# A change to a kernel

A Trainium2 kernel in Tile for eight cores. Each change is traced through the code before it is run; then its result is given, and at the end why.

## The inputs

From the reference program:

~~~python
kernel_name = 'mk_adj_ffn_d2_adj_r2_7ddf5a'
~~~

The reference program's inputs, by name, type and shape, before any split over the cores:

~~~text
x: bfloat16 [3327, 256]
adj: bfloat16 [3327, 3327]
L0_gnn_weight: bfloat16 [256, 256]
L0_gnn_bias: bfloat16 [256]
L0_gnn_node_w: bfloat16 [256, 1]
L0_gnn_edge_w: bfloat16 [256, 256]
L0_ffn_Wg: bfloat16 [256, 8]
L0_ffn_bg: bfloat16 [8]
L0_ffn_W1: bfloat16 [8, 256, 512]
L0_ffn_W3: bfloat16 [8, 256, 512]
L0_ffn_W2: bfloat16 [8, 512, 256]
L1_gnn_W: bfloat16 [256, 256]
L1_gnn_b: bfloat16 [256]
L1_ffn_gate_w: bfloat16 [8, 256]
L1_ffn_w1: bfloat16 [8, 1024, 256]
L1_ffn_b1: bfloat16 [8, 1024]
L1_ffn_w2: bfloat16 [8, 256, 1024]
L1_ffn_b2: bfloat16 [8, 256]
~~~

## The kernel

This version passes the check below.

~~~python
import concourse.bass as bass
import concourse.tile as tile
from concourse import mybir
ALU = mybir.AluOpType
ACT = mybir.ActivationFunctionType
AX = mybir.AxisListType
BF = mybir.dt.bfloat16
F32 = mybir.dt.float32
N = 3327
T = 416
D = 256
R = 8
MT = [128, 128, 128, 32]
NEG = -9000000000000000.0
GROUPS = [list(range(8))]
def input_shard_spec():
    ax = ("core_a", "core_b", "hbm")
    return {
        "L1_ffn_w1": (ax, None, None),
        "L1_ffn_w2": (ax, None, None),
    }
def kernel(tc, ins, outs):
    nc = tc.nc
    out = outs[0]
    because = "rank index is below 8"
    sp_pid = nc.sync.partition_id()
    sp_start = nc.s_assert_within(nc.sync.snap(sp_pid * T), 0, 2912, skip_runtime_bounds_check_because=because)
    sp_last = nc.s_assert_within(nc.sync.snap(sp_pid * T + (T - 1) - sp_pid // 7), 415, N - 1, skip_runtime_bounds_check_because=because)
    ac_pid = nc.scalar.partition_id()
    ac_start = nc.s_assert_within(nc.scalar.snap(ac_pid * T), 0, 2912, skip_runtime_bounds_check_because=because)
    ac_last = nc.s_assert_within(nc.scalar.snap(ac_pid * T + (T - 1) - ac_pid // 7), 415, N - 1, skip_runtime_bounds_check_because=because)
    from contextlib import ExitStack
    with ExitStack() as st:
        cpool = st.enter_context(tc.sbuf_pool(name="const", bufs=1))
        wk = st.enter_context(tc.sbuf_pool(name="work", bufs=2))
        dram = st.enter_context(tc.tile_pool(name="dram", bufs=1, space=bass.MemoryType.DRAM))
        xb = cpool.tile([128, 4, D], BF, name="xb")
        nc.sync.dma_start(out=xb[:, 0:3, :], in_=ins["x"][bass.ds(sp_start, 384), :].rearrange("(g p) d -> p g d", p=128))
        nc.sync.dma_start(out=xb[:31, 3, :], in_=ins["x"][bass.ds(sp_start + 384, 31), :])
        nc.sync.dma_start(out=xb[31:32, 3, :], in_=ins["x"][bass.ds(sp_last, 1), :])
        ew = cpool.tile([128, 2, D], BF, name="ew")
        nc.scalar.dma_start(out=ew[:], in_=ins["L0_gnn_edge_w"][:].rearrange("(k p) c -> p k c", p=128))
        gw = cpool.tile([128, 2, D], BF, name="gw")
        nc.scalar.dma_start(out=gw[:], in_=ins["L0_gnn_weight"][:].rearrange("(k p) c -> p k c", p=128))
        nw = cpool.tile([128, D], BF, name="nw")
        nc.scalar.dma_start(out=nw[:], in_=ins["L0_gnn_node_w"][:].rearrange("d o -> (o d)").partition_broadcast(128))
        bias0 = cpool.tile([128, D], BF, name="bias0")
        nc.scalar.dma_start(out=bias0[:], in_=ins["L0_gnn_bias"][:].partition_broadcast(128))
        w1n = cpool.tile([128, 2, D], BF, name="w1n")
        nc.scalar.dma_start(out=w1n[:], in_=ins["L1_gnn_W"][:].rearrange("(k p) c -> p k c", p=128))
        bias1 = cpool.tile([128, D], BF, name="bias1")
        nc.scalar.dma_start(out=bias1[:], in_=ins["L1_gnn_b"][:].partition_broadcast(128))
        wg = cpool.tile([128, 2, 8], BF, name="wg")
        nc.scalar.dma_start(out=wg[:], in_=ins["L0_ffn_Wg"][:].rearrange("(k p) e -> p k e", p=128))
        bg = cpool.tile([128, 8], BF, name="bg")
        nc.scalar.dma_start(out=bg[:], in_=ins["L0_ffn_bg"][:].partition_broadcast(128))
        gwn = cpool.tile([8, D], BF, name="gwn")
        nc.scalar.dma_start(out=gwn[:], in_=ins["L1_ffn_gate_w"][:])
        b1n = cpool.tile([64, 128], BF, name="b1n")
        nc.scalar.dma_start(out=b1n[:], in_=ins["L1_ffn_b1"][:].rearrange("e (m p) -> (e m) p", p=128))
        b2n = cpool.tile([8, D], BF, name="b2n")
        nc.scalar.dma_start(out=b2n[:], in_=ins["L1_ffn_b2"][:])
        ident = cpool.tile([128, 128], BF, name="ident")
        nc.gpsimd.memset(ident[:], 1.0)
        nc.gpsimd.affine_select(ident[:], ident[:], pattern=[[-1, 128]], compare_op=ALU.is_equal, fill=0.0, base=0, channel_multiplier=1)
        identf = cpool.tile([128, 128], F32, name="identf")
        nc.gpsimd.memset(identf[:], 1.0)
        nc.gpsimd.affine_select(identf[:], identf[:], pattern=[[-1, 128]], compare_op=ALU.is_equal, fill=0.0, base=0, channel_multiplier=1)
        onesf = cpool.tile([128, 128], F32, name="onesf")
        nc.gpsimd.memset(onesf[:], 1.0)
        nhalf = cpool.tile([128, 4], F32, name="nhalf")
        nc.gpsimd.memset(nhalf[:], -0.5)
        x = cpool.tile([128, 4, D], F32, name="x")
        xn = cpool.tile([128, 4, D], BF, name="xn")
        xnT = cpool.tile([128, 2, T], BF, name="xnT")
        adjT = cpool.tile([128, 26, T], BF, name="adjT")
        w0 = cpool.tile([128, 8, 3072], BF, name="w0")
        adj_src = ins["adj"]
        def ln_stats(src):
            mv = wk.tile([128, 4, 2], F32, name="mv")
            nc.gpsimd.memset(mv[:], 1.0)
            for g in range(4):
                m = MT[g]
                s6 = wk.tile([128, 6], F32, name="s6")
                nc.vector.bn_stats(s6[:m, :], src[:m, g, :])
                nc.vector.bn_aggr(mv[:m, g, :], s6[:m, :])
            rstd = wk.tile([128, 4], F32, name="rstd")
            nc.vector.tensor_scalar_add(rstd[:], mv[:, :, 1], 1e-5)
            nc.gpsimd.tensor_tensor(rstd[:], rstd[:], nhalf[:], ALU.pow)
            return mv, rstd
        def ln_apply(dst, src, mv, rstd):
            for g in range(4):
                m = MT[g]
                nc.vector.tensor_scalar(dst[:m, g, :], src[:m, g, :], mv[:m, g, 0:1], rstd[:m, g:g + 1], ALU.subtract, ALU.mult)
        def transpose_x(psp):
            for k in range(2):
                pt = psp.tile([128, 512], BF, name="pt")
                for g in range(4):
                    m = MT[g]
                    nc.tensor.transpose(pt[:, g * 128:g * 128 + m], xn[:m, g, k * 128:(k + 1) * 128], ident[:m, :m])
                nc.vector.tensor_copy(xnT[:, k, :], pt[:, :T])
        with ExitStack() as s2:
            ap = s2.enter_context(tc.sbuf_pool(name="att", bufs=1))
            sp = s2.enter_context(tc.sbuf_pool(name="att2", bufs=2))
            psT = s2.enter_context(tc.psum_pool(name="psT", bufs=2))
            psS = s2.enter_context(tc.psum_pool(name="psS", bufs=4))
            psO = s2.enter_context(tc.psum_pool(name="psO", bufs=2))
            adj = ap.tile([128, 4, N + 1], BF, name="adj")
            nc.vector.memset(adj[:, :, N:N + 1], 0.0)
            for g in range(4):
                m = MT[g]
                eng, stt = (nc.sync, sp_start) if g % 2 == 0 else (nc.scalar, ac_start)
                if g == 3:
                    m = 31
                    eng.dma_start(out=adj[31:32, g, :N], in_=adj_src[bass.ds(ac_last, 1), :])
                eng.dma_start(out=adj[:m, g, :N], in_=adj_src[bass.ds(stt + g * 128, m), :])
            wn = sp.tile([128, 4096], BF, name="wn", tag="S")
            nc.sync.dma_start(out=wn[:, 0:2048].rearrange("p (m d) -> p m d", m=8), in_=ins["L1_ffn_w1"][:].rearrange("o (m p) d -> p (o m) d", p=128))
            nc.scalar.dma_start(out=wn[:, 2048:4096].rearrange("p (k h) -> p k h", k=2), in_=ins["L1_ffn_w2"][:].rearrange("o (k p) h -> p (o k) h", p=128))
            mv, rstd = ln_stats(xb)
            xnf = sp.tile([128, 4, D], F32, name="xnf", tag="P")
            ln_apply(xnf, xb, mv, rstd)
            for g in range(4):
                m = MT[g]
                nc.vector.tensor_copy(xn[:m, g, :], xnf[:m, g, :])
                nc.vector.tensor_tensor(x[:m, g, :], xb[:m, g, :], bias0[:m, :], ALU.add)
            nl = ap.tile([128, 4], F32, name="nl")
            nc.gpsimd.memset(nl[:], -1e30)
            for g in range(4):
                m = MT[g]
                junk = wk.tile([128, D], F32, name="junk", bufs=1)
                nc.vector.scalar_tensor_tensor(junk[:m, :], xnf[:m, g, :], 1.0, nw[:m, :], ALU.mult, ALU.mult, accum_out=nl[:m, g:g + 1])
            transpose_x(psT)
            snd = ap.tile([128, 1600], BF, name="snd")
            srem = ap.tile([32, D], BF, name="srem")
            for c in range(2):
                ps = psS.tile([128, 512], F32, name="ps")
                for k in range(2):
                    nc.tensor.matmul(ps[:, :T], ew[:, k, c * 128:(c + 1) * 128], xnT[:, k, :], start=(k == 0), stop=(k == 1))
                nc.scalar.copy(snd[:, c * T:(c + 1) * T], ps[:, :T])
            for g in range(4):
                m = MT[g]
                ps = psS.tile([128, 512], F32, name="ps")
                for k in range(2):
                    nc.tensor.matmul(ps[:m, :D], xnT[:, k, g * 128:g * 128 + m], gw[:, k, :], start=(k == 0), stop=(k == 1))
                if g < 3:
                    nc.scalar.copy(snd[:, 832 + g * D:832 + (g + 1) * D], ps[:, :D])
                else:
                    nc.scalar.copy(srem[:, :], ps[:32, :D])
            g1 = ap.tile([128, R, 1600], BF, name="g1")
            g1r = ap.tile([128, 2, D], BF, name="g1r")
            g1n = ap.tile([128, R, 4], F32, name="g1n")
            with tc.collective(replica_groups=GROUPS, shared_outs=[g1[:], g1r[:], g1n[:]], sems=1) as cc:
                (recv,) = cc.sems
                tot = 0
                tot += cc.remote_dma_broadcast_einops(g1n[:], nl[:], remote_sem=recv, repeat="R p f -> S p R f")
                tot += cc.remote_dma_broadcast_einops(g1[:], snd[:], remote_sem=recv, repeat="R p f -> S p R f")
                for h in range(2):
                    tot += cc.remote_dma_broadcast_einops(g1r[:, h, :], srem[16 * h:16 * h + 16, :], remote_sem=recv, repeat="R p f -> S (R p) f")
                cc.wait_inc(recv, tot, acquire=[g1[:], g1r[:], g1n[:]])
            for e in range(8):
                nc.vector.tensor_copy(w0[:, e, 0:1], g1r[:, 0, 0:1])
                nc.vector.tensor_copy(w0[:, e, 1024:1025], g1r[:, 0, 0:1])
                nc.vector.tensor_copy(w0[:, e, 2048:2049], g1r[:, 0, 0:1])
                eng = nc.sync if e % 2 == 0 else nc.scalar
                eng.dma_start(out=w0[:, e, 0:1024].rearrange("p (k h) -> p k h", k=2), in_=ins["L0_ffn_W1"][e].rearrange("(k p) h -> p k h", p=128))
                eng.dma_start(out=w0[:, e, 1024:2048].rearrange("p (k h) -> p k h", k=2), in_=ins["L0_ffn_W3"][e].rearrange("(k p) h -> p k h", p=128))
                eng.dma_start(out=w0[:, e, 2048:3072].rearrange("p (m d) -> p m d", m=4), in_=ins["L0_ffn_W2"][e].rearrange("(m p) d -> p m d", p=128))
            def rem_cols(eng, src_ap, m):
                t = wk.tile([128, 256], BF, name="remt", bufs=6)
                sv = src_ap.rearrange("p (r k) -> p r k", k=T)
                for h in range(2):
                    eng.tensor_copy(t[:m, h * 128:(h + 1) * 128].rearrange("p (r k) -> p r k", k=16), sv[:, :, 384 + 16 * h:400 + 16 * h])
                return t
            def tr_cols(dst, src_ap, m, j, rem):
                if j < 24:
                    r, g = divmod(j, 3)
                    c0 = T * r + g * 128
                    v = src_ap[:, c0:c0 + 128]
                else:
                    v = rem[:m, (j - 24) * 128:(j - 23) * 128]
                nc.tensor.transpose(dst, v, ident[:m, :m])
            arem = [rem_cols(nc.gpsimd, adj[:MT[g], g, :], MT[g]) for g in range(4)]
            for j in range(26):
                pt = psT.tile([128, 512], BF, name="pt")
                for g in range(4):
                    m = MT[g]
                    tr_cols(pt[:, g * 128:g * 128 + m], adj[:m, g, :], m, j, arem[g])
                nc.scalar.copy(adjT[:, j, :], pt[:, :T])
            for g in range(4):
                m = MT[g]
                nc.vector.tensor_scalar(adj[:m, g, :N], adj[:m, g, :N], 0.0, NEG, ALU.is_le, ALU.mult)
            wl = cpool.tile([128, 4096], BF, name="wl")
            for k in range(2):
                for q in range(2):
                    pt = psT.tile([128, 512], BF, name="pt")
                    for mm in range(4):
                        m = q * 4 + mm
                        nc.tensor.transpose(pt[:, mm * 128:(mm + 1) * 128], wn[:, m * 256 + k * 128:m * 256 + k * 128 + 128], ident[:])
                    nc.scalar.copy(wl[:, k * 1024 + q * 512:k * 1024 + (q + 1) * 512], pt[:])
            for q in range(4):
                pt = psT.tile([128, 512], BF, name="pt")
                for mm in range(2):
                    for k in range(2):
                        m = q * 2 + mm
                        nc.tensor.transpose(pt[:, (mm * 2 + k) * 128:(mm * 2 + k + 1) * 128], wn[:, 2048 + k * 1024 + m * 128:2048 + k * 1024 + m * 128 + 128], ident[:])
                nc.scalar.copy(wl[:, 2048 + q * 512:2048 + (q + 1) * 512], pt[:])
            na = ap.tile([128, 4], F32, name="na")
            nc.gpsimd.affine_select(g1n[:, 7, 3:4], g1n[:, 7, 3:4], pattern=[[0, 1]], compare_op=ALU.not_equal, fill=-1e30, base=-31, channel_multiplier=1)
            pm = wk.tile([128, 1], F32, name="pm")
            nc.vector.reduce_max(pm[:], g1n[:].rearrange("p r g -> p (r g)"), axis=AX.X)
            ps = psO.tile([128, 512], F32, name="po")
            nc.tensor.transpose(ps[:1, :128], pm[:], identf[:])
            gm = wk.tile([1, 1], F32, name="gm")
            nc.vector.reduce_max(gm[:], ps[:1, :128], axis=AX.X)
            ps = psO.tile([128, 512], F32, name="po")
            nc.tensor.matmul(ps[:, :1], onesf[:1, :], gm[:], start=True, stop=True)
            ngm = wk.tile([128, 1], F32, name="ngm")
            nc.vector.tensor_scalar_mul(ngm[:], ps[:, :1], -1.0)
            ex = wk.tile([128, 32], F32, name="ex")
            exs = wk.tile([128, 1], F32, name="exs")
            nc.scalar.activation(ex[:], g1n[:].rearrange("p r g -> p (r g)"), ACT.Exp, bias=ngm[:], accum_out=exs[:])
            ps = psO.tile([128, 512], F32, name="po")
            nc.tensor.matmul(ps[:, :1], onesf[:], exs[:], start=True, stop=True)
            rs = wk.tile([128, 1], F32, name="rs")
            nc.vector.reciprocal(rs[:], ps[:, :1])
            nc.scalar.activation(na[:], nl[:], ACT.Exp, bias=ngm[:])
            nc.vector.tensor_scalar(na[:], na[:], rs[:], None, ALU.mult)
            for g in range(4):
                m = MT[g]
                S = sp.tile([128, N], F32, name="S", tag="S")
                mx = wk.tile([128, R], F32, name="mx")
                for r in range(R):
                    c0 = T * r
                    n = T - 1 if r == 7 else T
                    ps = psS.tile([128, 512], F32, name="ps")
                    for c in range(2):
                        nc.tensor.matmul(ps[:m, :n], snd[:, c * T + g * 128:c * T + g * 128 + m], g1[:, r, c * T:c * T + n], start=(c == 0), stop=(c == 1))
                    nc.vector.tensor_tensor_reduce(S[:m, c0:c0 + n], ps[:m, :n], adj[:m, g, c0:c0 + n], 1.0, -3e38, ALU.add, ALU.max, mx[:m, r:r + 1])
                nm = wk.tile([128, 1], F32, name="nm")
                nc.vector.tensor_reduce(nm[:m], mx[:m, :], AX.X, ALU.max, negate=True)
                P = sp.tile([128, N + 1], BF, name="P", tag="P")
                nc.gpsimd.memset(P[:m, N:N + 1], 0.0)
                sm = wk.tile([128, 1], F32, name="sm")
                nc.scalar.activation(P[:m, :N], S[:m, :], ACT.Exp, bias=nm[:m], accum_out=sm[:m])
                prem = rem_cols(nc.vector, P[:m, :], m)
                AT = sp.tile([128, 26, 128], BF, name="AT", bufs=1)
                for q in range(7):
                    js = list(range(q * 4, min(26, q * 4 + 4)))
                    pt = psT.tile([128, 512], BF, name="pt")
                    ptv = pt[:].rearrange("p (j i) -> p j i", i=128)
                    for i, j in enumerate(js):
                        tr_cols(ptv[:, i, :m], P[:m, :], m, j, prem)
                    nc.vector.tensor_tensor(AT[:, js[0]:js[-1] + 1, :m], ptv[:, :len(js), :m], adjT[:, js[0]:js[-1] + 1, g * 128:g * 128 + m], ALU.mult)
                po = psO.tile([128, 512], F32, name="po")
                for j in range(26):
                    if j < 24:
                        r, gg = divmod(j, 3)
                        rhs = g1[:, r, 832 + gg * D:832 + (gg + 1) * D]
                    else:
                        rhs = g1r[:, j - 24, :]
                    nc.tensor.matmul(po[:m, :D], AT[:, j, :m], rhs, start=(j == 0), stop=(j == 25))
                sc = wk.tile([128, 1], F32, name="sc")
                nc.vector.reciprocal(sc[:m], sm[:m])
                nc.vector.tensor_tensor(sc[:m], sc[:m], na[:m, g:g + 1], ALU.mult)
                nc.vector.scalar_tensor_tensor(x[:m, g, :], po[:m, :D], sc[:m], x[:m, g, :], ALU.mult, ALU.add)
        fp = st.enter_context(tc.sbuf_pool(name="ffn", bufs=2))
        psT = st.enter_context(tc.psum_pool(name="psT2", bufs=2))
        psH = st.enter_context(tc.psum_pool(name="psH", bufs=4))
        psY = st.enter_context(tc.psum_pool(name="psY", bufs=2))
        w1p = st.enter_context(tc.sbuf_pool(name="w1p", bufs=1))
        wL = w1p.tile([128, R, 4096], BF, name="wL")
        with tc.collective(replica_groups=GROUPS, shared_outs=[wL[:]], sems=1) as cc:
            (recv,) = cc.sems
            tot = cc.remote_dma_broadcast_einops(wL[:], wl[:], remote_sem=recv, repeat="R p f -> S p R f")
            cc.wait_inc(recv, tot, acquire=[wL[:]])
        w1T = cpool.tile([128, 2, D], BF, name="w1T")
        for k in range(2):
            pt = psT.tile([128, 512], BF, name="pt")
            for k2 in range(2):
                nc.tensor.transpose(pt[:, k2 * 128:(k2 + 1) * 128], w1n[:, k2, k * 128:(k + 1) * 128], ident[:])
            nc.vector.tensor_copy(w1T[:, k, :], pt[:, :D])
        gT1 = cpool.tile([128, 2, 8], BF, name="gT1")
        pt = psT.tile([128, 512], BF, name="pt")
        for k in range(2):
            nc.tensor.transpose(pt[:, k * 8:(k + 1) * 8], gwn[:, k * 128:(k + 1) * 128], ident[:8, :8])
        nc.vector.tensor_copy(gT1[:].rearrange("p k e -> p (k e)"), pt[:, :16])
        b1T = cpool.tile([128, 64], F32, name="b1T")
        pt = psT.tile([128, 512], BF, name="pt")
        nc.tensor.transpose(pt[:, :64], b1n[:], ident[:64, :64])
        nc.vector.tensor_copy(b1T[:], pt[:, :64])
        def gates(wgt, bgt):
            gt = wk.tile([128, 4, 8], F32, name="gt")
            for g in range(4):
                m = MT[g]
                ps = psY.tile([128, 512], F32, name="py")
                for k in range(2):
                    nc.tensor.matmul(ps[:m, :8], xnT[:, k, g * 128:g * 128 + m], wgt[:, k, :], start=(k == 0), stop=(k == 1))
                lg = wk.tile([128, 8], F32, name="lg")
                if bgt is not None:
                    nc.vector.tensor_tensor(lg[:m], ps[:m, :8], bgt[:m, :], ALU.add)
                else:
                    nc.vector.tensor_copy(lg[:m], ps[:m, :8])
                t8 = wk.tile([128, 8], F32, name="t8")
                nc.vector.max(t8[:m], lg[:m])
                nb = wk.tile([128, 1], F32, name="nb")
                nc.vector.tensor_scalar(nb[:m], t8[:m, 0:1], t8[:m, 1:2], -0.5, ALU.add, ALU.mult)
                th = wk.tile([128, 8], F32, name="th")
                nc.scalar.activation(th[:m], lg[:m], ACT.Tanh, bias=nb[:m])
                nc.vector.tensor_scalar(th[:m], th[:m], 0.5, 0.5, ALU.mult, ALU.add)
                nc.vector.scalar_tensor_tensor(gt[:m, g, :], lg[:m], t8[:m, 1:2], th[:m], ALU.is_ge, ALU.mult)
            return gt
        mv, rstd = ln_stats(x)
        ln_apply(xn, x, mv, rstd)
        transpose_x(psT)
        gt = gates(wg, bg)
        for e in range(8):
            hT = fp.tile([128, 4, T], BF, name="hT")
            for m4 in range(4):
                pa = psH.tile([128, 512], F32, name="ph")
                pb = psH.tile([128, 512], F32, name="ph")
                for k in range(2):
                    nc.tensor.matmul(pa[:, :T], w0[:, e, k * 512 + m4 * 128:k * 512 + m4 * 128 + 128], xnT[:, k, :], start=(k == 0), stop=(k == 1))
                for k in range(2):
                    nc.tensor.matmul(pb[:, :T], w0[:, e, 1024 + k * 512 + m4 * 128:1024 + k * 512 + m4 * 128 + 128], xnT[:, k, :], start=(k == 0), stop=(k == 1))
                sl = fp.tile([128, T], F32, name="sl")
                nc.scalar.activation(sl[:], pa[:, :T], ACT.Silu)
                nc.vector.tensor_tensor(hT[:, m4, :], pb[:, :T], sl[:], ALU.mult)
            for g in range(4):
                m = MT[g]
                py = psY.tile([128, 512], F32, name="py")
                for m4 in range(4):
                    nc.tensor.matmul(py[:m, :D], hT[:, m4, g * 128:g * 128 + m], w0[:, e, 2048 + m4 * D:2048 + (m4 + 1) * D], start=(m4 == 0), stop=(m4 == 3))
                nc.vector.scalar_tensor_tensor(x[:m, g, :], py[:m, :D], gt[:m, g, e:e + 1], x[:m, g, :], ALU.mult, ALU.add)
        mv, rstd = ln_stats(x)
        ln_apply(xn, x, mv, rstd)
        g2 = w1p.tile([128, R, 3 * D], BF, name="g2")
        g2r = w1p.tile([128, 2, D], BF, name="g2r")
        with tc.collective(replica_groups=GROUPS, shared_outs=[g2[:], g2r[:]], sems=1) as cc:
            (recv,) = cc.sems
            tot = cc.remote_dma_broadcast_einops(g2[:], xn[:, 0:3, :].rearrange("p g d -> p (g d)"), remote_sem=recv, repeat="R p f -> S p R f")
            for h in range(2):
                tot += cc.remote_dma_broadcast_einops(g2r[:, h, :], xn[16 * h:16 * h + 16, 3, :], remote_sem=recv, repeat="R p f -> S (R p) f")
            cc.wait_inc(recv, tot, acquire=[g2[:], g2r[:]])
        aggT = cpool.tile([128, 2, T], BF, name="aggT")
        pz = [psH.tile([128, 512], F32, name="ph") for _ in range(2)]
        for j in range(26):
            for c in range(2):
                if j < 24:
                    r, gg = divmod(j, 3)
                    lh = g2[:, r, gg * D + c * 128:gg * D + c * 128 + 128]
                else:
                    lh = g2r[:, j - 24, c * 128:(c + 1) * 128]
                nc.tensor.matmul(pz[c][:, :T], lh, adjT[:, j, :], start=(j == 0), stop=(j == 25))
        for c in range(2):
            nc.scalar.copy(aggT[:, c, :], pz[c][:, :T])
        for g in range(4):
            m = MT[g]
            py = psY.tile([128, 512], F32, name="py")
            for c in range(2):
                nc.tensor.matmul(py[:m, :D], aggT[:, c, g * 128:g * 128 + m], w1T[:, c, :], start=(c == 0), stop=(c == 1))
            t = fp.tile([128, D], F32, name="t")
            nc.vector.tensor_tensor(t[:m], py[:m, :D], bias1[:m, :], ALU.add)
            nc.vector.scalar_tensor_tensor(x[:m, g, :], t[:m], 0.0, x[:m, g, :], ALU.max, ALU.add)
        mv, rstd = ln_stats(x)
        ln_apply(xn, x, mv, rstd)
        transpose_x(psT)
        gt = gates(gT1, None)
        gtb = wk.tile([128, 4, 8], BF, name="gtb")
        gTt = wk.tile([8, T], BF, name="gTt")
        pt = psT.tile([128, 512], BF, name="pt")
        for g in range(4):
            m = MT[g]
            nc.vector.tensor_copy(gtb[:m, g, :], gt[:m, g, :])
            nc.tensor.transpose(pt[:8, g * 128:g * 128 + m], gtb[:m, g, :], ident[:m, :m])
        nc.vector.tensor_copy(gTt[:], pt[:8, :T])
        for g in range(4):
            m = MT[g]
            py = psY.tile([128, 512], F32, name="py")
            nc.tensor.matmul(py[:m, :D], gTt[:, g * 128:g * 128 + m], b2n[:], start=True, stop=True)
            nc.vector.tensor_tensor(x[:m, g, :], py[:m, :D], x[:m, g, :], ALU.add)
        for e in range(8):
            hT = fp.tile([128, 8, T], BF, name="hT1")
            for m8 in range(8):
                pa = psH.tile([128, 512], F32, name="ph")
                for k in range(2):
                    nc.tensor.matmul(pa[:, :T], wL[:, e, k * 1024 + m8 * 128:k * 1024 + m8 * 128 + 128], xnT[:, k, :], start=(k == 0), stop=(k == 1))
                nc.scalar.activation(hT[:, m8, :], pa[:, :T], ACT.Gelu, bias=b1T[:, e * 8 + m8:e * 8 + m8 + 1])
            for g in range(4):
                m = MT[g]
                py = psY.tile([128, 512], F32, name="py")
                for m8 in range(8):
                    nc.tensor.matmul(py[:m, :D], hT[:, m8, g * 128:g * 128 + m], wL[:, e, 2048 + m8 * D:2048 + (m8 + 1) * D], start=(m8 == 0), stop=(m8 == 7))
                nc.vector.scalar_tensor_tensor(x[:m, g, :], py[:m, :D], gt[:m, g, e:e + 1], x[:m, g, :], ALU.mult, ALU.add)
        ob = cpool.tile([128, 4, D], BF, name="ob")
        for g in range(4):
            m = MT[g]
            nc.vector.tensor_copy(ob[:m, g, :], x[:m, g, :])
        od = dram.tile([R, T, D], BF, name="od")
        with tc.collective(replica_groups=GROUPS, shared_outs=[od[:]], sems=1) as cc:
            (recv,) = cc.sems
            tot = 0
            for g in range(4):
                m = MT[g]
                tot += cc.remote_dma_broadcast_einops(od[:, g * 128:g * 128 + m, :], ob[:m, g, :], remote_sem=recv, repeat="R p f -> S R p f")
            cc.wait_inc(recv, tot, acquire=[od[:]])
        nc.sync.dma_start(out=out[0:4 * T, :], in_=od[0:4].rearrange("r t d -> (r t) d"))
        nc.scalar.dma_start(out=out[4 * T:N, :], in_=od[4:8].rearrange("r t d -> (r t) d")[:N - 4 * T, :])
~~~

## The check

Each version is built for the chip and then run in the instruction-level simulator with its race detector on. The run must end, and the outputs must be finite and agree with the reference within bounds. A version can fail by a data race, a semaphore race, a deadlock, NaN or inf, wrong values, a read of memory that it has not written, or a refusal by the build. The simulator fills memory that was never written with NaN and refuses most reads of bytes that still belong to an earlier tile. Tile gives a tile its slot at its first write; tiles of one tag take their slots in the order in which the code first writes them, while other ready work may be reordered; a deadlock over slots is found when the kernel is built. The race detector takes semaphore waits and drains, with what follows from them, as order. Queue order serves between TensorE's matmuls and transposes, except in the row-tile case below; on another engine it does not order a compute instruction's write after an earlier compute instruction's read, whatever the distance. It also counts as data races, when nothing orders them, two engines on one PSUM bank and 32-partition quadrant, reads included; two matmuls from different row tiles of one tiling mode into one bank and quadrant; and two Pool instructions in which different Q7 cores both read or both write the same 16 partitions, the cores being counted from each operand's start partition. A wait on an engine's compute instruction covers its earlier compute instructions. Most reads of SBUF or PSUM bytes last written under another tensor's name are refused, padding included.

## Change 1, to the kernel above

~~~diff
--- before.py
+++ after.py
@@ -6,6 +6,9 @@
 AX = mybir.AxisListType
 BF = mybir.dt.bfloat16
 F32 = mybir.dt.float32
+F16 = mybir.dt.float16
+ET = mybir.EngineType
+NS = 896
 N = 3327
 T = 416
 D = 256
@@ -34,17 +37,19 @@
         cpool = st.enter_context(tc.sbuf_pool(name="const", bufs=1))
         wk = st.enter_context(tc.sbuf_pool(name="work", bufs=2))
         dram = st.enter_context(tc.tile_pool(name="dram", bufs=1, space=bass.MemoryType.DRAM))
-        xb = cpool.tile([128, 4, D], BF, name="xb")
+        s2 = ExitStack()
+        ap = s2.enter_context(tc.sbuf_pool(name="att", bufs=1))
+        xb = cpool.tile([128, 4, D], BF, name="xb", tag="xb")
         nc.sync.dma_start(out=xb[:, 0:3, :], in_=ins["x"][bass.ds(sp_start, 384), :].rearrange("(g p) d -> p g d", p=128))
         nc.sync.dma_start(out=xb[:31, 3, :], in_=ins["x"][bass.ds(sp_start + 384, 31), :])
         nc.sync.dma_start(out=xb[31:32, 3, :], in_=ins["x"][bass.ds(sp_last, 1), :])
-        ew = cpool.tile([128, 2, D], BF, name="ew")
+        ew = ap.tile([128, 2, D], BF, name="ew")
         nc.scalar.dma_start(out=ew[:], in_=ins["L0_gnn_edge_w"][:].rearrange("(k p) c -> p k c", p=128))
-        gw = cpool.tile([128, 2, D], BF, name="gw")
+        gw = ap.tile([128, 2, D], BF, name="gw")
         nc.scalar.dma_start(out=gw[:], in_=ins["L0_gnn_weight"][:].rearrange("(k p) c -> p k c", p=128))
-        nw = cpool.tile([128, D], BF, name="nw")
+        nw = ap.tile([128, D], BF, name="nw")
         nc.scalar.dma_start(out=nw[:], in_=ins["L0_gnn_node_w"][:].rearrange("d o -> (o d)").partition_broadcast(128))
-        bias0 = cpool.tile([128, D], BF, name="bias0")
+        bias0 = ap.tile([128, D], BF, name="bias0")
         nc.scalar.dma_start(out=bias0[:], in_=ins["L0_gnn_bias"][:].partition_broadcast(128))
         w1n = cpool.tile([128, 2, D], BF, name="w1n")
         nc.scalar.dma_start(out=w1n[:], in_=ins["L1_gnn_W"][:].rearrange("(k p) c -> p k c", p=128))
@@ -74,7 +79,7 @@
         xn = cpool.tile([128, 4, D], BF, name="xn")
         xnT = cpool.tile([128, 2, T], BF, name="xnT")
         adjT = cpool.tile([128, 26, T], BF, name="adjT")
-        w0 = cpool.tile([128, 8, 3072], BF, name="w0")
+        w0 = cpool.tile([128, 8, 3072], BF, name="w0", tag="w0")
         adj_src = ins["adj"]
         def ln_stats(src):
             mv = wk.tile([128, 4, 2], F32, name="mv")
@@ -99,8 +104,7 @@
                     m = MT[g]
                     nc.tensor.transpose(pt[:, g * 128:g * 128 + m], xn[:m, g, k * 128:(k + 1) * 128], ident[:m, :m])
                 nc.vector.tensor_copy(xnT[:, k, :], pt[:, :T])
-        with ExitStack() as s2:
-            ap = s2.enter_context(tc.sbuf_pool(name="att", bufs=1))
+        with s2:
             sp = s2.enter_context(tc.sbuf_pool(name="att2", bufs=2))
             psT = s2.enter_context(tc.psum_pool(name="psT", bufs=2))
             psS = s2.enter_context(tc.psum_pool(name="psS", bufs=4))
@@ -128,7 +132,7 @@
             nc.gpsimd.memset(nl[:], -1e30)
             for g in range(4):
                 m = MT[g]
-                junk = wk.tile([128, D], F32, name="junk", bufs=1)
+                junk = ap.tile([128, D], F32, name="junk")
                 nc.vector.scalar_tensor_tensor(junk[:m, :], xnf[:m, g, :], 1.0, nw[:m, :], ALU.mult, ALU.mult, accum_out=nl[:m, g:g + 1])
             transpose_x(psT)
             snd = ap.tile([128, 1600], BF, name="snd")
@@ -190,7 +194,7 @@
             for g in range(4):
                 m = MT[g]
                 nc.vector.tensor_scalar(adj[:m, g, :N], adj[:m, g, :N], 0.0, NEG, ALU.is_le, ALU.mult)
-            wl = cpool.tile([128, 4096], BF, name="wl")
+            wl = cpool.tile([128, 4096], BF, name="wl", tag="wl")
             for k in range(2):
                 for q in range(2):
                     pt = psT.tile([128, 512], BF, name="pt")
@@ -268,12 +272,35 @@
         psT = st.enter_context(tc.psum_pool(name="psT2", bufs=2))
         psH = st.enter_context(tc.psum_pool(name="psH", bufs=4))
         psY = st.enter_context(tc.psum_pool(name="psY", bufs=2))
+        pyt = [psY.tile([128, 512], F32, name=f"py{i}", bufs=1) for i in range(2)]
+        pyc = [0]
+        for i in range(2):
+            nc.vector.memset(pyt[i][:], 0.0)
+        def pyn():
+            pyc[0] += 1
+            return pyt[pyc[0] % 2]
         w1p = st.enter_context(tc.sbuf_pool(name="w1p", bufs=1))
         wL = w1p.tile([128, R, 4096], BF, name="wL")
         with tc.collective(replica_groups=GROUPS, shared_outs=[wL[:]], sems=1) as cc:
             (recv,) = cc.sems
             tot = cc.remote_dma_broadcast_einops(wL[:], wl[:], remote_sem=recv, repeat="R p f -> S p R f")
             cc.wait_inc(recv, tot, acquire=[wL[:]])
+        ohp = st.enter_context(tc.sbuf_pool(name="ohp", bufs=1))
+        ioti = ohp.tile([128, NS], mybir.dt.int32, name="ioti", tag="oh")
+        nc.gpsimd.iota(ioti[:], pattern=[[1, NS]], base=0, channel_multiplier=0)
+        iot = ohp.tile([128, NS], F16, name="iot")
+        nc.gpsimd.tensor_copy(iot[:], ioti[:])
+        iot8 = ohp.tile([128, 8], F32, name="iot8")
+        nc.gpsimd.tensor_copy(iot8[:], ioti[:, 0:8])
+        onesb = ohp.tile([128, 128], BF, name="onesb")
+        nc.gpsimd.memset(onesb[:], 1.0)
+        tri = ohp.tile([128, 128], BF, name="tri")
+        nc.gpsimd.affine_select(tri[:], onesb[:], pattern=[[1, 128]], compare_op=ALU.is_gt, fill=0.0, base=0, channel_multiplier=-1)
+        yTp = cpool.tile([128, 2, 3 * T], BF, name="yTp", tag="wl")
+        hbp = [[ohp.tile([128, T], BF, name=f"hb{w}_{i}") for i in range(2)] for w in range(2)]
+        for w in range(2):
+            for i in range(2):
+                nc.gpsimd.memset(hbp[w][i][:], 0.0)
         w1T = cpool.tile([128, 2, D], BF, name="w1T")
         for k in range(2):
             pt = psT.tile([128, 512], BF, name="pt")
@@ -285,63 +312,195 @@
         for k in range(2):
             nc.tensor.transpose(pt[:, k * 8:(k + 1) * 8], gwn[:, k * 128:(k + 1) * 128], ident[:8, :8])
         nc.vector.tensor_copy(gT1[:].rearrange("p k e -> p (k e)"), pt[:, :16])
+        b2T = cpool.tile([128, 2, 8], F32, name="b2T")
+        pt = psT.tile([128, 512], BF, name="pt")
+        for k in range(2):
+            nc.tensor.transpose(pt[:, k * 8:(k + 1) * 8], b2n[:, k * 128:(k + 1) * 128], ident[:8, :8])
+        nc.vector.tensor_copy(b2T[:].rearrange("p k e -> p (k e)"), pt[:, :16])
         b1T = cpool.tile([128, 64], F32, name="b1T")
         pt = psT.tile([128, 512], BF, name="pt")
         nc.tensor.transpose(pt[:, :64], b1n[:], ident[:64, :64])
         nc.vector.tensor_copy(b1T[:], pt[:, :64])
-        def gates(wgt, bgt):
-            gt = wk.tile([128, 4, 8], F32, name="gt")
-            for g in range(4):
-                m = MT[g]
-                ps = psY.tile([128, 512], F32, name="py")
+        def route(layer, wgt, bgt):
+            lg = wk.tile([128, 4, 8], F32, name="lg")
+            nc.gpsimd.memset(lg[:], 0.0)
+            ps = pyn()
+            for g in range(4):
+                m = MT[g]
                 for k in range(2):
-                    nc.tensor.matmul(ps[:m, :8], xnT[:, k, g * 128:g * 128 + m], wgt[:, k, :], start=(k == 0), stop=(k == 1))
-                lg = wk.tile([128, 8], F32, name="lg")
+                    nc.tensor.matmul(ps[:m, g * 8:g * 8 + 8], xnT[:, k, g * 128:g * 128 + m], wgt[:, k, :], start=(k == 0), stop=(k == 1))
+            for g in range(4):
+                m = MT[g]
                 if bgt is not None:
-                    nc.vector.tensor_tensor(lg[:m], ps[:m, :8], bgt[:m, :], ALU.add)
+                    nc.vector.tensor_tensor(lg[:m, g, :], ps[:m, g * 8:g * 8 + 8], bgt[:m, :], ALU.add)
                 else:
-                    nc.vector.tensor_copy(lg[:m], ps[:m, :8])
-                t8 = wk.tile([128, 8], F32, name="t8")
-                nc.vector.max(t8[:m], lg[:m])
-                nb = wk.tile([128, 1], F32, name="nb")
-                nc.vector.tensor_scalar(nb[:m], t8[:m, 0:1], t8[:m, 1:2], -0.5, ALU.add, ALU.mult)
-                th = wk.tile([128, 8], F32, name="th")
-                nc.scalar.activation(th[:m], lg[:m], ACT.Tanh, bias=nb[:m])
-                nc.vector.tensor_scalar(th[:m], th[:m], 0.5, 0.5, ALU.mult, ALU.add)
-                nc.vector.scalar_tensor_tensor(gt[:m, g, :], lg[:m], t8[:m, 1:2], th[:m], ALU.is_ge, ALU.mult)
-            return gt
+                    nc.vector.tensor_copy(lg[:m, g, :], ps[:m, g * 8:g * 8 + 8])
+            t8 = wk.tile([128, 4, 8], F32, name="t8")
+            ix = wk.tile([128, 4, 8], mybir.dt.uint32, name="ix")
+            for g in range(4):
+                nc.vector.max(t8[:, g, :], lg[:, g, :])
+            for g in range(4):
+                nc.vector.max_index(ix[:, g, :], t8[:, g, :], lg[:, g, :])
+            ixf = wk.tile([128, 4, 2], F32, name="ixf")
+            nc.vector.tensor_copy(ixf[:], ix[:, :, 0:2])
+            i8b = iot8[:].unsqueeze(1).to_broadcast([128, 4, 8])
+            sel1 = wk.tile([128, 4, 8], F32, name="sel1")
+            sel2 = wk.tile([128, 4, 8], F32, name="sel2")
+            sel = wk.tile([128, 4, 8], BF, name="sel")
+            nc.vector.tensor_tensor(sel1[:], i8b, ixf[:, :, 0:1].to_broadcast([128, 4, 8]), ALU.is_equal)
+            nc.vector.tensor_tensor(sel2[:], i8b, ixf[:, :, 1:2].to_broadcast([128, 4, 8]), ALU.is_equal)
+            nc.vector.tensor_tensor(sel[:], sel1[:], sel2[:], ALU.add)
+            pc = pyn()
+            for g in range(4):
+                m = MT[g]
+                nc.tensor.matmul(pc[:, 32:40], onesb[:m, :], sel[:m, g, :], start=(g == 0), stop=(g == 3))
+            for g in range(4):
+                m = MT[g]
+                for g2 in range(g):
+                    nc.tensor.matmul(pc[:m, g * 8:g * 8 + 8], onesb[:, :m], sel[:, g2, :], start=(g2 == 0), stop=False)
+                nc.tensor.matmul(pc[:m, g * 8:g * 8 + 8], tri[:m, :m], sel[:m, g, :], start=(g == 0), stop=True)
+            cnt = wk.tile([128, 8], F32, name="cnt")
+            nc.vector.tensor_copy(cnt[:], pc[:, 32:40])
+            inc = wk.tile([128, 8], F32, name="inc")
+            nc.vector.tensor_tensor_scan(inc[:], onesf[:, 0:8], cnt[:], 0.0, ALU.mult, ALU.add)
+            off = wk.tile([128, 8], F32, name="off")
+            nc.vector.tensor_tensor(off[:], inc[:], cnt[:], ALU.subtract)
+            iv = wk.tile([128, 16], mybir.dt.int32, name="iv")
+            nc.vector.tensor_scalar(iv[:, 0:8], cnt[:], 1.0, None, ALU.max)
+            nc.vector.tensor_copy(iv[:, 8:16], off[:])
+            sl = wk.tile([128, 4, 8], F32, name="slot")
+            nc.gpsimd.memset(sl[:], 0.0)
+            for g in range(4):
+                m = MT[g]
+                nc.vector.tensor_tensor(sl[:m, g, :], pc[:m, g * 8:g * 8 + 8], off[:m, :], ALU.add)
+            s12 = wk.tile([128, 2, 4], F32, name="s12")
+            for i, sx in enumerate((sel1, sel2)):
+                tmp = wk.tile([128, 4, 8], F32, name="stmp")
+                nc.vector.tensor_tensor(tmp[:], sx[:], sl[:], ALU.mult)
+                nc.vector.tensor_reduce(s12[:, i, :], tmp[:], AX.X, ALU.add)
+            pr = wk.tile([128, 2, 4], F32, name="pr")
+            dv = wk.tile([128, 4], F32, name="dv")
+            nc.vector.tensor_tensor(dv[:], t8[:, :, 0], t8[:, :, 1], ALU.subtract)
+            th = wk.tile([128, 4], F32, name="th")
+            nc.scalar.activation(th[:], dv[:], ACT.Tanh, scale=0.5)
+            nc.vector.tensor_scalar(pr[:, 0, :], th[:], 0.5, 0.5, ALU.mult, ALU.add)
+            nc.vector.tensor_scalar(pr[:, 1, :], th[:], -0.5, 0.5, ALU.mult, ALU.add)
+            oh = ohp.tile([128, 2, 4, NS], BF, name="oh", tag="oh")
+            for g in range(4):
+                m = MT[g]
+                o2 = fp.tile([128, NS], BF, name="o2", bufs=1)
+                nc.vector.tensor_scalar(oh[:m, 0, g, :], iot[:m, :], s12[:m, 0, g:g + 1], pr[:m, 0, g:g + 1], ALU.is_equal, ALU.mult)
+                nc.vector.tensor_scalar(o2[:m], iot[:m, :], s12[:m, 1, g:g + 1], pr[:m, 1, g:g + 1], ALU.is_equal, ALU.mult)
+                nc.vector.tensor_tensor(oh[:m, 0, g, :], oh[:m, 0, g, :], o2[:m], ALU.add)
+                nc.vector.tensor_scalar(oh[:m, 1, g, :], oh[:m, 0, g, :], 0.0, None, ALU.is_gt)
+            base = 8 * layer
+            nreg = {}
+            for eng, et in ((nc.tensor, ET.PE), (nc.scalar, ET.Activation)):
+                vals = []
+                for q in range(2):
+                    _, v = nc.values_load_multi_w_load_instructions(iv[0:1, q * 4:q * 4 + 4], engines=[et], min_val=1, max_val=T, skip_runtime_bounds_check_because="counts of at most T tokens")
+                    vals += list(v)
+                srs = [eng.shape_register(base + e) for e in range(8)]
+                for q in range(2):
+                    eng.move_shape(srs[q * 4:q * 4 + 4], [[(1, vals[q * 4 + i])] for i in range(4)])
+                nreg[et] = srs
+            offs = {}
+            for et in (ET.DVE, ET.Activation):
+                vals = []
+                for q in range(2):
+                    _, v = nc.values_load_multi_w_load_instructions(iv[0:1, 8 + q * 4:8 + q * 4 + 4], engines=[et], min_val=0, max_val=2 * T, skip_runtime_bounds_check_because="counts of at most T tokens")
+                    vals += list(v)
+                offs[et] = vals
+            xgp = ohp.tile([128, 2, 3 * T], BF, name="xgp", tag="xgp")
+            nc.gpsimd.memset(xgp[:, :, 2 * T:], 0.0)
+            for k in range(2):
+                for c in range(2):
+                    ps = psH.tile([128, 512], F32, name="ph")
+                    for g in range(4):
+                        m = MT[g]
+                        nc.tensor.matmul(ps[:, :T], xn[:m, g, k * 128:(k + 1) * 128], oh[:m, 1, g, c * T:(c + 1) * T], start=(g == 0), stop=(g == 3))
+                    if c == 0:
+                        nc.vector.tensor_copy(xgp[:, k, c * T:(c + 1) * T], ps[:, :T])
+                    else:
+                        nc.scalar.copy(xgp[:, k, c * T:(c + 1) * T], ps[:, :T])
+            return oh, xgp, nreg, offs
+        def gate_transposes(oh):
+            PT = ohp.tile([128, 7, T], BF, name="PT")
+            for t in range(7):
+                pt = psT.tile([128, 512], BF, name="pt")
+                for g in range(4):
+                    m = MT[g]
+                    nc.tensor.transpose(pt[:, g * 128:g * 128 + m], oh[:m, 0, g, t * 128:(t + 1) * 128], ident[:m, :m])
+                nc.scalar.copy(PT[:, t, :], pt[:, :T])
+            return PT
+        def combine(PT):
+            ysc = ohp.tile([128, 7, D], BF, name="ysc", tag="xgp")
+            for t in range(7):
+                pt = psT.tile([128, 512], BF, name="pt")
+                for k in range(2):
+                    nc.tensor.transpose(pt[:, k * 128:(k + 1) * 128], yTp[:, k, t * 128:(t + 1) * 128], ident[:])
+                nc.vector.tensor_copy(ysc[:, t, :], pt[:, :D])
+            for g in range(4):
+                m = MT[g]
+                py = pyn()
+                for t in range(7):
+                    nc.tensor.matmul(py[:m, :D], PT[:, t, g * 128:g * 128 + m], ysc[:, t, :], start=(t == 0), stop=(t == 6))
+                nc.vector.tensor_tensor(x[:m, g, :], py[:m, :D], x[:m, g, :], ALU.add)
+        def unpack(e, xgp, offs):
+            xe = fp.tile([128, 2, T], BF, name="xe")
+            nc.vector.tensor_copy(xe[:], xgp[:, :, bass.ds(offs[ET.DVE][e], T)])
+            return xe
+        def sh(ap, srs, e):
+            return ap.shape_from_register(srs[e])
         mv, rstd = ln_stats(x)
         ln_apply(xn, x, mv, rstd)
         transpose_x(psT)
-        gt = gates(wg, bg)
-        for e in range(8):
+        oh, xgp, nreg, offs = route(0, wg, bg)
+        PR, AR = nreg[ET.PE], nreg[ET.Activation]
+        PT = gate_transposes(oh)
+        def l0_up(e):
+            xe = unpack(e, xgp, offs)
             hT = fp.tile([128, 4, T], BF, name="hT")
             for m4 in range(4):
-                pa = psH.tile([128, 512], F32, name="ph")
-                pb = psH.tile([128, 512], F32, name="ph")
-                for k in range(2):
-                    nc.tensor.matmul(pa[:, :T], w0[:, e, k * 512 + m4 * 128:k * 512 + m4 * 128 + 128], xnT[:, k, :], start=(k == 0), stop=(k == 1))
-                for k in range(2):
-                    nc.tensor.matmul(pb[:, :T], w0[:, e, 1024 + k * 512 + m4 * 128:1024 + k * 512 + m4 * 128 + 128], xnT[:, k, :], start=(k == 0), stop=(k == 1))
-                sl = fp.tile([128, T], F32, name="sl")
-                nc.scalar.activation(sl[:], pa[:, :T], ACT.Silu)
-                nc.vector.tensor_tensor(hT[:, m4, :], pb[:, :T], sl[:], ALU.mult)
-            for g in range(4):
-                m = MT[g]
-                py = psY.tile([128, 512], F32, name="py")
+                hh = []
+                for w in range(2):
+                    pa = psH.tile([128, 512], F32, name="ph")
+                    for k in range(2):
+                        c0 = w * 1024 + k * 512 + m4 * 128
+                        nc.tensor.matmul(sh(pa[:, :T], PR, e), w0[:, e, c0:c0 + 128], sh(xe[:, k, :], PR, e), start=(k == 0), stop=(k == 1))
+                    hb = hbp[w][(e * 4 + m4) % 2]
+                    nc.scalar.activation(sh(hb[:], AR, e), sh(pa[:, :T], AR, e), ACT.Silu if w == 0 else ACT.Identity)
+                    hh.append(hb)
+                nc.vector.tensor_tensor(hT[:, m4, :], hh[0][:], hh[1][:], ALU.mult)
+            return hT
+        def l0_down(e, hT):
+            for k in range(2):
+                py = pyn()
                 for m4 in range(4):
-                    nc.tensor.matmul(py[:m, :D], hT[:, m4, g * 128:g * 128 + m], w0[:, e, 2048 + m4 * D:2048 + (m4 + 1) * D], start=(m4 == 0), stop=(m4 == 3))
-                nc.vector.scalar_tensor_tensor(x[:m, g, :], py[:m, :D], gt[:m, g, e:e + 1], x[:m, g, :], ALU.mult, ALU.add)
+                    c0 = 2048 + m4 * D + k * 128
+                    nc.tensor.matmul(sh(py[:, :T], PR, e), w0[:, e, c0:c0 + 128], sh(hT[:, m4, :], PR, e), start=(m4 == 0), stop=(m4 == 3))
+                nc.scalar.copy(yTp[:, k, bass.ds(offs[ET.Activation][e], T)], py[:, :T])
+        prev = None
+        for e in range(8):
+            hT = l0_up(e)
+            if prev is not None:
+                l0_down(e - 1, prev)
+            prev = hT
+        l0_down(7, prev)
+        nc.gpsimd.memset(yTp[:, :, 2 * T:NS], 0.0)
+        combine(PT)
         mv, rstd = ln_stats(x)
         ln_apply(xn, x, mv, rstd)
-        g2 = w1p.tile([128, R, 3 * D], BF, name="g2")
-        g2r = w1p.tile([128, 2, D], BF, name="g2r")
-        with tc.collective(replica_groups=GROUPS, shared_outs=[g2[:], g2r[:]], sems=1) as cc:
+        wb = cpool.tile([128, 24576], BF, name="wb", tag="w0")
+        g2 = wb[:, 0:6144].rearrange("p (r f) -> p r f", r=8)
+        g2r = wb[:, 6144:6656].rearrange("p (h f) -> p h f", h=2)
+        h1T = [wb[:, 8192 + 3328 * i:8192 + 3328 * (i + 1)].rearrange("p (m t) -> p m t", m=8) for i in range(2)]
+        with tc.collective(replica_groups=GROUPS, shared_outs=[wb[:]], sems=1) as cc:
             (recv,) = cc.sems
-            tot = cc.remote_dma_broadcast_einops(g2[:], xn[:, 0:3, :].rearrange("p g d -> p (g d)"), remote_sem=recv, repeat="R p f -> S p R f")
+            tot = cc.remote_dma_broadcast_einops(g2, xn[:, 0:3, :].rearrange("p g d -> p (g d)"), remote_sem=recv, repeat="R p f -> S p R f")
             for h in range(2):
                 tot += cc.remote_dma_broadcast_einops(g2r[:, h, :], xn[16 * h:16 * h + 16, 3, :], remote_sem=recv, repeat="R p f -> S (R p) f")
-            cc.wait_inc(recv, tot, acquire=[g2[:], g2r[:]])
+            cc.wait_inc(recv, tot, acquire=[wb[:]])
         aggT = cpool.tile([128, 2, T], BF, name="aggT")
         pz = [psH.tile([128, 512], F32, name="ph") for _ in range(2)]
         for j in range(26):
@@ -356,43 +515,45 @@
             nc.scalar.copy(aggT[:, c, :], pz[c][:, :T])
         for g in range(4):
             m = MT[g]
-            py = psY.tile([128, 512], F32, name="py")
+            py = pyn()
             for c in range(2):
                 nc.tensor.matmul(py[:m, :D], aggT[:, c, g * 128:g * 128 + m], w1T[:, c, :], start=(c == 0), stop=(c == 1))
-            t = fp.tile([128, D], F32, name="t")
+            t = wb[:, 16384 + 512 * (g % 2):16896 + 512 * (g % 2)].bitcast(F32)
             nc.vector.tensor_tensor(t[:m], py[:m, :D], bias1[:m, :], ALU.add)
             nc.vector.scalar_tensor_tensor(x[:m, g, :], t[:m], 0.0, x[:m, g, :], ALU.max, ALU.add)
         mv, rstd = ln_stats(x)
         ln_apply(xn, x, mv, rstd)
         transpose_x(psT)
-        gt = gates(gT1, None)
-        gtb = wk.tile([128, 4, 8], BF, name="gtb")
-        gTt = wk.tile([8, T], BF, name="gTt")
-        pt = psT.tile([128, 512], BF, name="pt")
-        for g in range(4):
-            m = MT[g]
-            nc.vector.tensor_copy(gtb[:m, g, :], gt[:m, g, :])
-            nc.tensor.transpose(pt[:8, g * 128:g * 128 + m], gtb[:m, g, :], ident[:m, :m])
-        nc.vector.tensor_copy(gTt[:], pt[:8, :T])
-        for g in range(4):
-            m = MT[g]
-            py = psY.tile([128, 512], F32, name="py")
-            nc.tensor.matmul(py[:m, :D], gTt[:, g * 128:g * 128 + m], b2n[:], start=True, stop=True)
-            nc.vector.tensor_tensor(x[:m, g, :], py[:m, :D], x[:m, g, :], ALU.add)
-        for e in range(8):
-            hT = fp.tile([128, 8, T], BF, name="hT1")
+        oh, xgp, nreg, offs = route(1, gT1, None)
+        PR, AR = nreg[ET.PE], nreg[ET.Activation]
+        PT = gate_transposes(oh)
+        def l1_up(e):
+            xe = unpack(e, xgp, offs)
+            hT = h1T[e % 2]
             for m8 in range(8):
                 pa = psH.tile([128, 512], F32, name="ph")
                 for k in range(2):
-                    nc.tensor.matmul(pa[:, :T], wL[:, e, k * 1024 + m8 * 128:k * 1024 + m8 * 128 + 128], xnT[:, k, :], start=(k == 0), stop=(k == 1))
-                nc.scalar.activation(hT[:, m8, :], pa[:, :T], ACT.Gelu, bias=b1T[:, e * 8 + m8:e * 8 + m8 + 1])
-            for g in range(4):
-                m = MT[g]
-                py = psY.tile([128, 512], F32, name="py")
+                    c0 = k * 1024 + m8 * 128
+                    nc.tensor.matmul(sh(pa[:, :T], PR, e), wL[:, e, c0:c0 + 128], sh(xe[:, k, :], PR, e), start=(k == 0), stop=(k == 1))
+                nc.scalar.activation(sh(hT[:, m8, :], AR, e), sh(pa[:, :T], AR, e), ACT.Gelu, bias=b1T[:, e * 8 + m8:e * 8 + m8 + 1])
+            return hT
+        def l1_down(e, hT):
+            for k in range(2):
+                py = pyn()
                 for m8 in range(8):
-                    nc.tensor.matmul(py[:m, :D], hT[:, m8, g * 128:g * 128 + m], wL[:, e, 2048 + m8 * D:2048 + (m8 + 1) * D], start=(m8 == 0), stop=(m8 == 7))
-                nc.vector.scalar_tensor_tensor(x[:m, g, :], py[:m, :D], gt[:m, g, e:e + 1], x[:m, g, :], ALU.mult, ALU.add)
-        ob = cpool.tile([128, 4, D], BF, name="ob")
+                    c0 = 2048 + m8 * D + k * 128
+                    nc.tensor.matmul(sh(py[:, :T], PR, e), wL[:, e, c0:c0 + 128], sh(hT[:, m8, :], PR, e), start=(m8 == 0), stop=(m8 == 7))
+                nc.vector.tensor_scalar(yTp[:, k, bass.ds(offs[ET.DVE][e], T)], py[:, :T], b2T[:, k, e:e + 1], None, ALU.add)
+        prev = None
+        for e in range(8):
+            hT = l1_up(e)
+            if prev is not None:
+                l1_down(e - 1, prev)
+            prev = hT
+        l1_down(7, prev)
+        nc.gpsimd.memset(yTp[:, :, 2 * T:NS], 0.0)
+        combine(PT)
+        ob = cpool.tile([128, 4, D], BF, name="ob", tag="xb")
         for g in range(4):
             m = MT[g]
             nc.vector.tensor_copy(ob[:m, g, :], x[:m, g, :])
~~~

### Trace

1. Hunks in order.
 - Constants: F16, ET, `NS = 896`.
 - `att` is opened early; `ew`, `gw`, `nw`, `bias0` and `junk` move into it.
 - Tags `xb`, `w0` and `wl` are named so that `ob`, `wb` and `yTp` can reuse their slots.
 - `psY` becomes two fixed tiles `py0`, `py1`, zeroed once and handed out by `pyn()`.
 - New pool `ohp`: iota tables, `onesb`, `tri`, four `hb` buffers, `oh`, `xgp`/`ysc`, `PT`.
 - `gates` becomes `route`: top-2 indices, prefix counts, slots, registers, shape registers, one-hot gather.
 - Both expert loops run on packed tokens with register lengths and offsets; `combine` scatters back.
 - `g2`, `g2r`, `t` and layer 1's `hT` become views of `wb`.

2. Space, attention phase, bytes per partition. `cpool`: xb 2048, w1n 1024, bias1 512, wg and bg 64, gwn 512, b1n 256, b2n 512, ident 256, identf and onesf 1024, nhalf 32, x 4096, xn 2048, xnT 1664, adjT 21632, w0 49152, wl 8192, w1T 1024, gT1 32, b2T 64, b1T 256, aggT 1664 = 96064. `wk` with 32-byte padding: about 6656. `att`: 3072 moved weights, adj 26624, junk 1024, snd 3200, srem 512, g1 25600, g1r 1024, small 192 = 61248. `att2`: 2·13312 + 2·6656 + 6656 = 46592. Total 210560, against about 208 KiB usable (the Trainium skill's SBUF page). The same sum for the passing version is 212288, so this phase shrank.

3. Space, expert phase. `ffn`: hT 6656, xe 3328, o2 1792 = 11776. `w1p`: wL 65536. `ohp`: oh 14336, iot 1792, iot8 32, onesb and tri 512, hb 3328, xgp 4992, PT 5824 = 30816. With 96064 + 6656 the total is 210848. It fits with about 2,000 bytes left. PSUM: `pt` 2, `ph` 4, `py0` and `py1` one each: 8 banks.

4. Do slots of shared tags wait for each other in a cycle? `oh` tag: `ioti`, then `oh` of layer 0, then of layer 1; `ioti` is last read by the copies to `iot` and `iot8`. `xgp` tag: xgp, ysc, xgp, ysc; the last `unpack` of a layer precedes `combine`, and `combine` precedes the next `route`. `PT` is read in `combine` before the next one is written. `hT` has two slots: up(0), up(1), down(0), up(2), so slot 0 is free by up(2). `hb` and `py` carry distinct names. No cycle.

5. Is routing arithmetic right? `tri` keeps 1 where j − p > 0, so as `lhsT` it counts earlier rows p < i. Group g adds all ones over groups below it: g=0 has one matmul (start and stop), g=3 has three full groups and a 32-row one. Column block 32:40 sums 128+128+128+32 rows, each with two picks: the total is 832 = 2T. The scan gives inclusive sums and `off` the exclusive ones. Slots run 0..831; `iot` in fp16 holds integers to 895 exactly (below 2048).

6. Do `first_mm` clears damage `pc`? The 32:40 group ends before the next group starts, and each g group is finished before the following start. The Trainium skill's PSUM page says the clear removes bits over the bank and quadrants, not data. No two groups are open together, so the values survive. All reads come through DVE, and Tile orders them per bank.

7. Padding rows: rows 32..127 of group 3 have `lg` zeroed by `nc.gpsimd.memset(lg[:], 0.0)`. `t8`, `ix`, `sel` and `th` are thus finite and written; matmuls over group 3 read `sel[:m, g, :]` with m=32. `sl` is memset before its partial writes. `oh` is read only for `:m`.

8. Gather: `xn[:m, g, k*128..]` against `oh[:m, 1, g, c*T..]` gives features by slot. c=0 and c=1 cover 0..831; the memset covers 832..1247. `unpack` reads `off` to `off+416`, with `off` at most 832, so at most 1248 = 3T. All bytes are written and the end is in bounds.

9. Register lengths: does a full-width read meet unwritten bytes?
 - Layer 0: `pa` is written and read over the same n. `hb` is written over n but read over 416; its four buffers were zeroed, and stale columns stay finite.
 - `hT` is then full.
 - `py[:, :T]` is read over 416 though matmul wrote n; `nc.vector.memset(pyt[i][:], 0.0)` wrote the rest under the same name.
 - Layer 1: `h1T` is a view of `wb` with unwritten columns, but both the Gelu write and the matmul read go through the length register.
 - The length is max(count, 1), so no zero-length operand arises.

10. Packed output: expert e writes 416 columns at off[e], of which n are good. Expert e+1 starts at off[e] + count[e] and overwrites the excess. Trip e=0 writes 0..415; a middle trip overwrites its predecessor's tail; e=7 ends at 832 in good columns with the excess up to 1247. Then `nc.gpsimd.memset(yTp[:, :, 2 * T:NS], 0.0)` clears 832..895. An empty expert writes one junk slot, which the next expert or the memset overwrites. This rests on order between writes at runtime offsets: the writes name one tile in program order, and Tile draws write-after-write edges on it.

11. Does `wb` let peers overwrite `w0` in use? It is in the tag `w0` slot, 49152 bytes either way, and is declared in `shared_outs=[wb[:]]`. `wL` already lands on recycled `att` bytes under the same collective form, and the collective's ready signal stands between slot and peers. View ranges: g2 0..6143, g2r 6144..6655, h1T 8192..14847, t 16384..17407. They are disjoint, and each is written before it is read.

12. Gates: 0.5·tanh(dv/2)+0.5 for the first pick and its complement for the second equal the former gate formula. The binary mask is gate > 0; it would fail only if tanh saturated at a logit gap near 17, which layer-normalised inputs do not suggest. `b2T` is added before gating, giving the sum of gate times bias as before. Layer 0 has no bias. bf16 rounding of y and gate is a small extra error.

13. Operand legality. The new GpSimd work touches only SBUF: iota, memsets, casts and `affine_select`. DVE `max_index` takes 8 values. Narrow types are never written to PSUM by DVE or ACT; the `py` memset is fp32. Matmul widths are at most 416. Row groups start at partition 0 throughout. bf16 at odd SBUF offsets is aligned to its element.

14. Registers: each layer takes its own shape registers, 0..7 and 8..15, so layer 1 does not rewrite lengths still in use. The definitions of `move_shape` and the register budget are left out, and nothing printed shows a limit exceeded.

15. Weighing: space closes with about 2 KiB left, bank count closes, and partial writes are covered by zeroed buffers. The riskiest new access is the full-width read of `py[:, :T]` behind a short matmul, closed by the memset of `pyt`. Next are the overlapping writes of `yTp`, closed by program order and the final memset. Remaining risk lies in the register builders. A pass is forecast.

Verdict before the run: it passes the check (chance of passing: 74 in 100).

### Result

The version passed the check.

## Why change 1 passed

A near version read memory that it had not written, or went out of bounds:

~~~text
concourse.bass_interp.WorkerFailure: Worker process crashed during simulation: 1 (exit code 1), 2 (exit code 1), 3 (exit code 1), 4 (exit code 1), 5 (exit code 1), 6 (exit code 1), 7 (exit code 1), 8 (exit code 1)
Worker 1 raised RuntimeError: Attempt to read data for psum tensor py_1445 (id: 146) accessed memory that's potentially conflicting with
- po_752 (line 259, id: 77)
- po_982 (line 259, id: 109)
(The other workers' errors are in this exception's `raised`, and on stderr.)
~~~

From that version to this one:

~~~diff
--- before.py
+++ after.py
@@ -273,4 +273,11 @@
         psH = st.enter_context(tc.psum_pool(name="psH", bufs=4))
         psY = st.enter_context(tc.psum_pool(name="psY", bufs=2))
+        pyt = [psY.tile([128, 512], F32, name=f"py{i}", bufs=1) for i in range(2)]
+        pyc = [0]
+        for i in range(2):
+            nc.vector.memset(pyt[i][:], 0.0)
+        def pyn():
+            pyc[0] += 1
+            return pyt[pyc[0] % 2]
         w1p = st.enter_context(tc.sbuf_pool(name="w1p", bufs=1))
         wL = w1p.tile([128, R, 4096], BF, name="wL")
@@ -318,5 +325,5 @@
             lg = wk.tile([128, 4, 8], F32, name="lg")
             nc.gpsimd.memset(lg[:], 0.0)
-            ps = psY.tile([128, 512], F32, name="py")
+            ps = pyn()
             for g in range(4):
                 m = MT[g]
@@ -344,5 +351,5 @@
             nc.vector.tensor_tensor(sel2[:], i8b, ixf[:, :, 1:2].to_broadcast([128, 4, 8]), ALU.is_equal)
             nc.vector.tensor_tensor(sel[:], sel1[:], sel2[:], ALU.add)
-            pc = psY.tile([128, 512], F32, name="py")
+            pc = pyn()
             for g in range(4):
                 m = MT[g]
@@ -436,5 +443,5 @@
             for g in range(4):
                 m = MT[g]
-                py = psY.tile([128, 512], F32, name="py")
+                py = pyn()
                 for t in range(7):
                     nc.tensor.matmul(py[:m, :D], PT[:, t, g * 128:g * 128 + m], ysc[:, t, :], start=(t == 0), stop=(t == 6))
@@ -469,5 +476,5 @@
         def l0_down(e, hT):
             for k in range(2):
-                py = psY.tile([128, 512], F32, name="py")
+                py = pyn()
                 for m4 in range(4):
                     c0 = 2048 + m4 * D + k * 128
@@ -509,5 +516,5 @@
         for g in range(4):
             m = MT[g]
-            py = psY.tile([128, 512], F32, name="py")
+            py = pyn()
             for c in range(2):
                 nc.tensor.matmul(py[:m, :D], aggT[:, c, g * 128:g * 128 + m], w1T[:, c, :], start=(c == 0), stop=(c == 1))
@@ -533,5 +540,5 @@
         def l1_down(e, hT):
             for k in range(2):
-                py = psY.tile([128, 512], F32, name="py")
+                py = pyn()
                 for m8 in range(8):
                     c0 = 2048 + m8 * D + k * 128
~~~

The risky spot is the down projection. The matmul writes `sh(py[:, :T], PR, e)`, only as many columns as expert e has tokens. The evacuation then reads all 416: `nc.scalar.copy(yTp[:, k, bass.ds(offs[ET.Activation][e], T)], py[:, :T])` in layer 0, a `tensor_scalar` in layer 1.

The near version took a fresh tile per call, `py = psY.tile([128, 512], F32, name="py")`. Columns past the count were then never written under that tile's name, and the conflicting bytes still belonged to attention's `po` tiles. Its message says so: a read of psum tensor `py_1445` conflicts with `po_752` and `po_982`. Which down call it was is not printed, but it must be one of them: every other read of a `py` tile covers only what that tile's matmuls wrote.

Here `pyt` holds two tiles allocated once, and `nc.vector.memset(pyt[i][:], 0.0)` writes every column under those names. Later calls leave only finite leftovers of `py0` or `py1` beyond the count. These land beyond the expert's slots in `yTp`, where the next expert's write or the final `memset` of `2 * T:NS` replaces those below column `NS`; `combine` reads no further.

The deciding rule, that most reads of bytes last written under another tensor's name are refused, comes from the check and the message. The PSUM page adds that unwritten bytes keep old data.

On a chip. No chip run of this version is shown, and a pass in the simulator leaves that open.

The trace in hindsight. The forecast was right. Step 9 decided it, and step 15 named the same read and memset.

Step 2's total stands: 96064 + 6656 + 61248 + 46592 is 210560, and its `cpool` list rightly omits `ob`, which shares `xb`'s slot. Its 212288 for the passing version is given without an addition but also checks: 101120 in `cpool`, 7424 in `wk`, 57152 in `att` and 46592 in `att2`.

Step 13's "Matmul widths are at most 416" holds for the new matmuls.

Steps 10 and 11 rest on Tile's edges at runtime offsets and on a ready signal that no line prints; step 14 rests on left-out register builders. The pass settles these for the simulator only. Step 12's saturation gap is a guess about the inputs.

To carry over. When a matmul's width comes from a register but its evacuation reads a fixed width, check who wrote the remaining PSUM columns under that same tile's name; a fresh tile per call leaves them unwritten, while fixed tiles zeroed once do not.
